# A change to a kernel

A Trainium2 kernel in raw Bass. Each change is traced through the code before it is run; then its result is given, and at the end why.

## The inputs

From the reference program:

~~~python
kernel_name = 'mk_seq_postln_d1_jaxref_r4_b520e2'
~~~

The reference program's inputs, by name, type and shape:

~~~text
L0_attn_x: float32 [2, 2048, 256]
L0_attn_Wq: float32 [256, 256]
L0_attn_Wk: float32 [256, 256]
L0_attn_Wv: float32 [256, 256]
L0_attn_u: float32 [16, 16]
L0_attn_v: float32 [16, 16]
L0_attn_Wo: float32 [256, 256]
L0_attn_bo: float32 [256]
L0_ffn_router_w: float32 [8, 256]
L0_ffn_w1_w: float32 [8, 1024, 256]
L0_ffn_w1_b: float32 [8, 1024]
L0_ffn_w2_w: float32 [8, 256, 1024]
L0_ffn_w2_b: float32 [8, 256]
L0_ffn_wg_w: float32 [8, 1024, 256]
L0_ffn_wg_b: float32 [8, 1024]
~~~

## The kernel

This version passes the check below. Parts that the changes do not touch are left out, as marked.

~~~python
from contextlib import ExitStack
import numpy as np
import concourse.bass as bass
from concourse import mybir
F32 = mybir.dt.float32
F16 = mybir.dt.float16
BF16 = mybir.dt.bfloat16
I32 = mybir.dt.int32
U32 = mybir.dt.uint32
ALU = mybir.AluOpType
ACT = mybir.ActivationFunctionType
AX = mybir.AxisListType.X
P = 128
B, S, C, H = 2, 2048, 256, 16
DK = C // H
CT = C // P
E, F = 8, 1024
FT = F // P
CH = 512
NCH = S // CH
QT = CH // P
KT = S // P
QUAD = 4
NQ = H // QUAD
NIT = B * NQ
NTOK = B * S
NT = NTOK // P
W = S + 8
BLK = 256
NBLK = NTOK * 2 // BLK + E
SCALE = 1.0 / float(DK) ** 0.5
NEG = -1.0e30
EPS = 1e-5
NSPLIT = 3 * 2 * DK
ONE_ROW = NSPLIT
BIG_ROWS = NSPLIT + 1
def constants():
    half = DK // 2
    expo = np.arange(0, DK, 2, dtype=np.float32) / np.float32(DK)
    freq = (np.float32(1.0) / np.power(np.float32(10000.0), expo).astype(np.float32)).astype(np.float64)
    tok = np.arange(S, dtype=np.float64)
    rot = np.zeros((P, 4, S), np.float32)
    for r in range(P):
        d = r % DK
        w = freq[d % half]
        for k, base in ((0, 0.0), (2, float(S))):
            ang = (tok + base) * w
            own = -np.cos(ang) if d < half else np.cos(ang)
            rot[r, k] = own
            rot[r, k + 1] = np.sin(ang)
    ang = tok[None, :] * freq[:, None]
    p = np.concatenate([np.sin(ang), np.cos(ang)], 0)
    hi = p.astype(np.float16)
    lo = (p - hi.astype(np.float64)).astype(np.float16)
    pk = np.stack([hi, lo])
    r, s = np.meshgrid(np.arange(P), np.arange(P), indexing="ij")
    gt, lt, eq = ((np.where(m, 0.0, NEG)) for m in (r > s, r < s, r == s))
    mask = np.concatenate([gt] * 4 + [lt] + [eq] * 4, 1).astype(np.float32)
    ident = np.eye(P, dtype=np.float32)
# ... lines 60 to 66 stand in the diff
        def sem(name):
            return ctx.enter_context(nc.semaphore(name))
        rot = sb("rot", [P, 4, S], F32)
        wq = sb("wq", [P, CT, C], F32)
        wqs = sb("wqs", [P, CT, C], F32)
        wk = sb("wk", [P, CT, C], F32)
        wv = sb("wv", [P, CT, C], F32)
        bias = sb("bias", [P, 3, CT], F32)
        xT = sb("xT", [P, 2, CT, CH], F32)
        stg = sb("stg", [P, 2, 8, CH], F16)
# ... lines 77 to 83 stand in the diff
        x_in = [sem(f"a_x_in{i}") for i in range(2)]
        vst_ready = sem("a_vst_ready")
        qk_ready = sem("a_qk_ready")
        v_ready = sem("a_v_ready")
        first_hi = sem("a_first_hi")
        rot_prod = sem("a_rot_prod")
        rot_sum = sem("a_rot_sum")
        rot_hi = sem("a_rot_hi")
        dve_done = sem("a_dve_done")
        pool_done = sem("a_pool_done")
# ... lines 94 to 103 stand in the diff
        @block.sync
        def _(sp):
            sp.dma_start(xT[:, 0], d["xT"][0]).then_inc(x_in[0], 16)
# ... lines 107 to 113 stand in the diff
                    nxt = b * 4 + (ch + 1) if ch < NCH - 1 else (b * 4 + 4) % 8
                    sp.dma_start(xT[:, (ch + 1) % 2], d["xT"][bass.ds(nxt, 1)].rearrange("a p t n -> p (a t) n")
                                 ).then_inc(x_in[(ch + 1) % 2], 16)
                    for ht in range(CT):
                        st = b * 8 + (2 * ch + ht)
                        row = b * C + ht * P
                        sp.wait_ge(dve_done, st + 1 + 2)
                        sp.wait_ge(pool_done, st + 1 + 2)
                        q = g["qs"].rearrange("k r n -> r k n")
                        sp.dma_start(q[bass.ds(row, P), 0:4, ch * CH + 1:(ch + 1) * CH + 1],
                                     stg[:, ht, 0:4, :]).then_inc(stored[ht], 16)
                        o = 1 if ch == 0 else 0
                        sp.dma_start(q[bass.ds(row, P), 4:6, ch * CH + o:(ch + 1) * CH],
                                     stg[:, ht, 4:6, o:]).then_inc(stored[ht], 16)
                        k = g["ks"].rearrange("k r n -> r k n")
                        sp.dma_start(k[bass.ds(row, P), :, ch * CH:(ch + 1) * CH],
                                     stg[:, ht, 6:8, :]).then_inc(stored[ht], 16)
                        sp.wait_ge(v_copied, st + 1 + 2)
                        for i in range(2):
                            tok = ch * CH + (2 * ht + i) * P
                            for_quads = g["vs"].rearrange("(a t) n -> t a n", t=S)
                            sp.dma_start(for_quads[tok:tok + P, bass.ds(b * NQ, NQ), :],
                                         vst[:, ht, i].rearrange("p (a c) n -> p a (c n)", a=NQ)
                                         ).then_inc(v_stored[ht], 16)
            for s in stored:
                sp.wait_ge(s, OUT * (B * NCH + 1))
            with nc.allow_non_contiguous_dma(reason="one column"):
                q = g["qs"]
                for dst, src in ((0, 0), (1, 1), (2, 2), (3, 3), (4, 2), (5, 3)):
                    sp.dma_start(q[dst, :, 0:1], q[src, :, S:S + 1]).then_inc(misc, 16)
# ... lines 144 to 148 left out
        def _(pe):
            pe.wait_ge(const_in, 16 * NCONST)
            with pe.Fori(0, B) as b:
                for ch in range(NCH):
                    xp = ch % 2
                    pe.wait_ge(x_in[xp], b * 32 + 16 * (ch // 2 + 1))
                    for ht in range(CT):
                        st = b * 8 + (2 * ch + ht)
                        pe.wait_ge(dve_done, st - 1 + 2)
                        pe.wait_ge(first_hi, 2 * (st - 1) + 4)
                        for n, w in enumerate((wq, wqs, wk)):
                            for ct in range(CT):
                                last = nc.tensor.matmul(pq[:, ht, n, :], w[:, ct, ht * P:(ht + 1) * P],
                                                        xT[:, xp, ct, :], start=(ct == 0), stop=(ct == CT - 1))
                        last.then_inc(qk_ready, 1)
                        pe.wait_ge(v_copied, st - 1 + 2)
                        for i in range(2):
                            for ct in range(CT):
                                t = 2 * ht + i
                                last = nc.tensor.matmul(pv[:, ht, i, :], xT[:, xp, ct, t * P:(t + 1) * P],
                                                        wv[:, ct, :], start=(ct == 0), stop=(ct == CT - 1))
# ... lines 170 to 175 stand in the diff
            act.sem_inc(v_copied, 2)
            with act.Fori(0, B) as b:
                for ch in range(NCH):
                    for ht in range(CT):
                        st = b * 8 + (2 * ch + ht)
                        use = b * 4 + ch
                        act.wait_ge(qk_ready, st + 1)
                        act.wait_ge(stored[ht], OUT * use + OUT)
                        nc.scalar.activation(stg[:, ht, 0, :], pq[:, ht, 0, :], ACT.Identity, bias=bias[:, 0, ht:ht + 1]
                                             ).then_inc(first_hi, 1)
                        nc.scalar.activation(stg[:, ht, 6, :], pq[:, ht, 2, :], ACT.Copy).then_inc(first_hi, 1)
                        act.wait_ge(v_ready, st + 1)
                        act.wait_ge(v_stored[ht], VOUT * use + VOUT)
                        nc.scalar.activation(vst[:, ht, :, :, 0:DK],
                                             pv[:, ht].rearrange("p i (h d) -> p i h d", h=H), ACT.Copy
                                             ).then_inc(v_copied, 1)
                        for n in range(2):
                            act.wait_ge(rot_sum, 2 * st + (n + 1))
                            nc.scalar.activation(stg[:, ht, 2 + 2 * n, :], turned[:, ht, n, :], ACT.Copy
                                                 ).then_inc(rot_hi, 1)
# ... lines 196 to 202 stand in the diff
            dve.wait_ge(const_in, 16 * NCONST)
            with dve.Fori(0, B) as b:
                for ch in range(NCH):
                    for ht in range(CT):
# ... lines 207 to 212 stand in the diff
                            if n == 0:
                                dve.wait_ge(first_hi, 2 * st + 1 + 4)
                            nc.vector.scalar_tensor_tensor(
                                out=prod[:, ht, n, :], in0=pq[:, ht, n % 2, :], scalar=bias[:, 1 + n % 2, ht:ht + 1],
                                in1=rot[:, n, cols], op0=ALU.add, op1=ALU.mult).then_inc(rot_prod, 1)
                        dve.wait_ge(first_hi, 2 * st + 2 + 4)
                        dve.wait_ge(stored[ht], OUT * use + OUT)
                        nc.vector.scalar_tensor_tensor(
                            out=stg[:, ht, 1, :], in0=pq[:, ht, 0, :], scalar=bias[:, 0, ht:ht + 1],
                            in1=stg[:, ht, 0, :], op0=ALU.add, op1=ALU.subtract)
                        nc.vector.tensor_tensor(stg[:, ht, 7, :], pq[:, ht, 2, :], stg[:, ht, 6, :], ALU.subtract
                                                ).then_inc(dve_done, 1)
        @block.gpsimd
        def _(pool):
            pool.sem_inc(pool_done, 2)
            for s in stored:
# ... lines 229 to 238 stand in the diff
                        st = b * 8 + (2 * ch + ht)
                        for n in range(2):
                            pool.wait_ge(rot_prod, 4 * st + (n + 3))
                            nc.gpsimd.tensor_tensor(turned[:, ht, n, :], prod[:, ht, 2 * n, :],
                                                    prod[:, ht, 2 * n + 1, :], ALU.add).then_inc(rot_sum, 1)
                        for n in range(2):
                            pool.wait_ge(rot_hi, 2 * st + (n + 1))
# ... lines 246 to 253 stand in the diff
        def sem(name):
            return ctx.enter_context(nc.semaphore(name))
        NMAX = QUAD * QT * 5
        SLOTS = NMAX + 2
        STEPS = KT + 2
        TILES = 2 * STEPS
        NM = 3
# ... lines 261 to 275 stand in the diff
        summed = sb("summed", [P, CH], F32)
        rsum = sb("rsum", [P, QT, QUAD], F32)
# ... lines 278 to 286 stand in the diff
        kexp_in = [sem(f"b_kexp_in{i}") for i in range(4)]
        scores = sem("b_scores")
        exped = sem("b_exped")
        pv_done = sem("b_pv_done")
        evacuated = sem("b_evacuated")
        slot_full = sem("b_slot_full")
# ... lines 293 to 295 left out
        LOW, HIGH, SUP = range(3)
# ... lines 297 to 308 left out
            (2, k) for k in range(TURN_LAG, LEAD)]
        def number(n, pos, last):
            if last == "before":
                return pos
            if last and n == NIT * NCH - 1:
                return len(BEFORE) + SLOTS * (n - 1) + len(entries(True, False)) + pos
# ... lines 315 to 320 stand in the diff
                row = it * 4 * DK
                k = 0
                for cls in range(3):
                    for part3, half in ((0, 0), (1, 0), (2, 1)):
                        base = 32 * part3
                        src = g["qs"][half, bass.ds(row, 4 * DK), c * CH:(c + 1) * CH]
                        sp.dma_start(qop[base:base + DK, c, cls], src.rearrange("(h r) n -> r h n", h=QUAD)
                                     ).then_inc(q_in[c], 16)
                        kind = 2 * (1 if cls == LOW else 2) + half
                        if cls != SUP:
                            src = g["qs"][kind, bass.ds(row, 4 * DK), c * CH:(c + 1) * CH]
                            sp.dma_start(qop[base + DK:base + 2 * DK, c, cls], src.rearrange("(h r) n -> r h n", h=QUAD)
                                         ).then_inc(q_in[c], 16)
                        elif c == 0:
                            src = g["qs"][2 + half, bass.ds(row, 4 * DK), 0:1]
# ... lines 336 to 373 stand in the diff
                    n = it * NCH + c
# ... lines 375 to 397 stand in the diff
        @block.tensor
        def _(pe):
            def max_tile(c, i, k, bank):
                h, qt = divmod(i, QT)
                T = c * QT + qt
                q = lambda cls: qop[0:NSPLIT, c, cls, h, qt * P:(qt + 1) * P]
                if k < 4:
                    others = [t for t in range(KT) if t != T][4 * k:4 * k + 4]
                    col = 0
                    while others:
# ... lines 408 to 412 left out
                        last = nc.tensor.matmul(bank[:, col:col + width], q(cls), kmax[0:NSPLIT, h, run[0] * P:run[0] * P + width],
                                                start=True, stop=True, skip_group_check=True)
                        col += width
                else:
                    for n, cls in enumerate((LOW, HIGH, SUP)):
                        nc.tensor.matmul(bank[:, n * P:(n + 1) * P], q(cls), kmax[0:NSPLIT, h, T * P:(T + 1) * P],
                                         start=(n == 0), stop=False, skip_group_check=True)
                    last = nc.tensor.matmul(bank[:, 0:3 * P], identb[:, :], mask[:, 3 * P:6 * P],
                                            start=False, stop=True, skip_group_check=True)
                last.then_inc(slot_full, 1)
            def score_tile(c, t, pair, buf):
                for j in range(2):
                    h = 2 * pair + j
                    out = sc_ps[:, buf, j, :]
                    q = lambda cls, a, b: qop[0:BIG_ROWS, c, cls, h, a:b]
                    k = lambda kt: kexp[0:BIG_ROWS, h, kt * P:(kt + 1) * P]
                    if t < KT:
                        split = min(max(t - c * QT, 0), QT) * P
                        if t >= (c + 1) * QT:
                            split = CH
# ... lines 433 to 436 left out
                        if split < CH:
                            last = nc.tensor.matmul(out[:, split:CH], k(t), q(LOW, split, CH), start=True,
                                                    stop=not on_diag, skip_group_check=True)
                        if on_diag:
                            last = nc.tensor.matmul(out[:, split:split + P], identb[:, :], mask[:, 4 * P:5 * P],
                                                    start=False, stop=True, skip_group_check=True)
                    else:
                        cls, m = (HIGH, 0) if t == KT else (SUP, 5)
# ... lines 445 to 447 left out
                        last = nc.tensor.matmul(out[:, :], identb[:, :], mask[:, m * P:(m + 4) * P],
                                                start=False, stop=True, skip_group_check=True)
                last.then_inc(scores, 1)
            def values(c, t):
                for n in ([None] if t < KT else range(QT)):
                    for h in range(QUAD):
                        kt = t if t < KT else c * QT + n
                        cols = slice(0, CH) if t < KT else slice(n * P, (n + 1) * P)
                        last = nc.tensor.matmul(acc[32 * h:32 * h + 32, cols], vals[:, kt, h, :],
                                                prob[:, (2 * t + h // 2) % NP, h % 2, cols],
# ... lines 458 to 463 left out
            def needs_q(it, c):
                pe.wait_ge(q_in[c], (it + 1) * 16 * q_total[c])
            def emit(it, c, n, pos, entry, last):
                if entry == "maxima":
                    pe.wait_ge(max_done, n + 2)
                    bank = take_bank(n, pos, last)
# ... lines 470 to 475 stand in the diff
                    mm.then_inc(slot_full, 1)
                else:
                    off, k = entry
                    nit, nc_ = it + (c + off) // NCH, (c + off) % NCH
                    if k == 0:
                        needs_q(nit, nc_)
                    if nc_ == 0 and k % (QT * 5) == 0:
                        pe.wait_ge(kmax_in[k // (QT * 5)], (nit + 1) * 16 * 3)
                    max_tile(nc_, k // 5, k % 5, take_bank(n, pos, last))
            def first_scores(it, c, n):
                pe.wait_ge(m_in[c], (it + 1) * 16 * 3)
                pe.wait_ge(kexp_in[0], (it + 1) * 16 * 4)
# ... lines 488 to 496 stand in the diff
            def turn(it, last):
                for c in range(NCH):
                    n = it * NCH + c
                    nit, nc_ = (it, c + 1) if c < NCH - 1 else (it + 1, 0)
                    more = not (last and c == NCH - 1)
                    seq = body_entries(c, last)
# ... lines 503 to 512 left out
                    for t in range(1, STEPS + 1):
                        if t < STEPS:
                            if t < KT and t % 4 == 0:
                                pe.wait_ge(kexp_in[t // 4], (it + 1) * 16 * 4)
# ... lines 517 to 530 left out
            turn(NIT - 1, True)
            pe.wait_ge(evacuated, NIT * NCH + 2)
            pe.wait_ge(slot_free, number(NIT * NCH - 1, 1, True) + NM)
            for qt in range(QT):
                mm = nc.tensor.transpose(mx_ps[:, 0, qt * P:(qt + 1) * P], summed[:, qt * P:(qt + 1) * P], ident[:, :])
            mm.then_inc(slot_full, 1)
        @block.scalar
# ... lines 538 to 543 stand in the diff
                    if pair == 0:
                        act.wait_ge(pv_done, n * STEPS + t - 1 + 2)
                    nc.scalar.activation(prob[:, (2 * t + pair) % NP, :, :], sc_ps[:, pair, :, :], ACT.Exp, scale=SCALE
                                         ).then_inc(exped, 1)
            exp_step(0, 0, 0)
            def turn(it, last):
                for c in range(NCH):
# ... lines 551 to 554 left out
                        exp_step((c + 1) % NCH, n + 1, 0)
                    act.wait_ge(pv_done, (n + 1) * STEPS + 2)
                    seq = body_entries(c, last)
                    act.wait_ge(slot_full, number(n, seq.index("output"), last) + 1)
                    nc.scalar.activation(summed[:, :], acc[:, :], ACT.Copy).then_inc(evacuated, 1)
            with act.Fori(0, NIT - 1) as it:
                turn(it, False)
# ... lines 562 to 573 stand in the diff
                dve.wait_ge(slot_full, num + 1)
                bank = mx_ps[:, bank_no, :].rearrange("p (a h d) -> p a h d", a=QT, d=32)
                nc.vector.reciprocal(rsum[:, :, :], bank[:, :, :, DK]).then_inc(own, 1)
                dve.wait_ge(own, links)
                nc.vector.tensor_tensor(
                    heads_out[:, c_, :, bass.ds(turn_, 1), :].rearrange("p a o (h d) -> p a (o h) d", d=DK),
                    bank[:, :, :, 0:DK], rsum[:, :, :].unsqueeze(3).to_broadcast([P, QT, QUAD, DK]), ALU.mult
                    ).then_inc(slot_free, 1)
            def drain(it, c, n, seq, last):
                for pos, entry in enumerate(seq):
# ... lines 584 to 588 left out
                    if entry == "maxima":
                        nc.vector.tensor_copy(nmaxT[:, (c + 1) % 2, :], mx_ps[0:QUAD * QT, pos % NM, 0:P]
# ... lines 591 to 595 left out
                    width = CH if k % 5 < 3 else 3 * P
# ... lines 597 to 602 left out
            def turn(it, last):
                for c in range(NCH):
                    drain(it, c, it * NCH + c, body_entries(c, last), last)
            with dve.Fori(0, NIT - 1) as it:
                turn(it, False)
            turn(NIT - 1, True)
            divide_output(NIT, 0, 0, number(NIT * NCH - 1, 1, True))
# ... lines 610 to 617 stand in the diff
    return [((0, 1), (0, 1), S - 1), ((1, P), (0, 1), 0), ((0, P), (1, QT), P - 1)]
def rows_of(t, run, start):
    (a, z), (q0, q1), _ = run
    n = (z - a) * (q1 - q0)
    return t[bass.ds(start, n)].rearrange("(q p) n -> p q n", q=q1 - q0)
def stage_norm(nc, d, g, heads_out, x1, logits):
    with ExitStack() as ctx:
        def sb(name, shape, dt):
            return ctx.enter_context(nc.sbuf_tensor(name, shape, dt))
        def sem(name):
            return ctx.enter_context(nc.semaphore(name))
        GROUPS = B * NCH
        LAG = 2
        wo = sb("wo", [P, CT, C], F32)
        rw = sb("rw", [P, CT, E], F32)
        bo = sb("bo", [P, C], F32)
        ident = sb("identc", [P, P], F32)
        xres = sb("xres", [P, 2, QT, C], F32)
        xbias = sb("xbias", [P, 2, QT, C], F32)
        headsT = sb("headsT", [P, 2, QT, CT, P], F32)
        res = sb("res", [P, 2, QT, C], F32)
# ... lines 639 to 644 left out
        y_ps = ctx.enter_context(nc.psum_tensor("y_ps", [P, QT, C], F32))
        n_ps = ctx.enter_context(nc.psum_tensor("n_ps", [P, QT, CT, P], F32))
        l_ps = ctx.enter_context(nc.psum_tensor("l_ps", [P, CH], F32))
        const_in = sem("c_const_in")
# ... lines 649 to 664 left out
        def _(sp):
            sp.dma_start(ident[:, :], d["c_ident"]).then_inc(const_in, 16)
            sp.dma_start(wo[:, :, :], d["Wo"].rearrange("(t p) n -> p t n", p=P)).then_inc(const_in, 16)
            sp.dma_start(bo[:, :], d["bo"].to_broadcast([P, C])).then_inc(const_in, 16)
            sp.dma_start(rw[:, :, :], d["rw"].rearrange("(t p) n -> p t n", p=P)).then_inc(const_in, 16)
            for m in range(GROUPS):
# ... lines 671 to 673 left out
                for run in place_rows(c):
                    (a, z), (q0, q1), row = run
                    sp.dma_start(xres[a:z, m % 2, q0:q1], rows_of(d["x"], run, b * S + row)).then_inc(x_in[m % 2], 16)
        @block.gpsimd
        def _(pool):
            pool.wait_ge(const_in, 64)
            for m in range(GROUPS):
# ... lines 681 to 684 left out
                nc.gpsimd.tensor_tensor(xbias[:, m % 2], xres[:, m % 2],
                                        bo[:, :].unsqueeze(1).to_broadcast([P, QT, C]), ALU.add).then_inc(biased, 1)
        @block.tensor
        def _(pe):
            pe.wait_ge(const_in, 64)
            for m in range(GROUPS + LAG):
                r = m - LAG
                if m < GROUPS:
# ... lines 693 to 695 left out
                    for qt in range(QT):
                        for ct in range(CT):
                            at = (1 + b * NQ + 2 * ct)
                            two = heads_out[:, c, qt, at:at + 2, :].rearrange("p a n -> p (a n)")
                            last = nc.tensor.transpose(t_ps[:, qt, ct, :], two, ident[:, :])
                    last.then_inc(headsT_ps, 1)
                if r >= 0:
# ... lines 703 to 705 left out
                    for qt in range(QT):
                        for ct in range(CT):
                            last = nc.tensor.transpose(n_ps[:, qt, ct, :], x1[:, r * QT + qt, ct * P:(ct + 1) * P], ident[:, :])
# ... lines 709 to 770 left out
def load_weights(eng, d, w, e, par):
    for n, name in enumerate(("wg", "w1")):
        eng.dma_start(w["raw"][:, par, n].rearrange("p (t f) -> p t f", t=CT),
                      d[name][bass.ds(e, 1)].rearrange("a (t p) f -> p (a t) f", p=P)).then_inc(w["in"][par], 16)
    eng.dma_start(w["raw"][:, par, 2].rearrange("p (t n) -> p t n", t=FT),
                  d["w2"][bass.ds(e, 1)].rearrange("a (t p) n -> p (a t) n", p=P)).then_inc(w["in"][par], 16)
def stage_route(nc, d, g, w, x1, logits, gates, slots, bounds):
    with ExitStack() as ctx:
        def sb(name, shape, dt):
            return ctx.enter_context(nc.sbuf_tensor(name, shape, dt))
        def sem(name):
            return ctx.enter_context(nc.semaphore(name))
        full = [P, NT, E]
        order = sb("order", full, F32)
        before = sb("before", [P, P], F32)
# ... lines 786 to 790 left out
        both = sb("both", full, F32)
# ... lines 792 to 800 left out
        const_in = sem("d_const_in")
# ... lines 802 to 810 left out
        def _(sp):
            sp.dma_start(order[:, :, :].rearrange("p t e -> p (t e)"), d["c_order"]).then_inc(const_in, 16)
            sp.dma_start(before[:, :], d["c_before"]).then_inc(const_in, 16)
        @block.scalar
        def _(act):
# ... lines 816 to 820 left out
            for n in range(3):
                last = nc.scalar.activation(w["half"][:, 0, n, 0, :], w["raw"][:, 0, n, :], ACT.Copy)
# ... lines 823 to 830 left out
        def _(dve):
# ... lines 832 to 836 left out
            def wide(ap):
                return ap.unsqueeze(2).to_broadcast(full)
# ... lines 839 to 846 left out
            dve.wait_ge(const_in, 32)
# ... lines 848 to 866 left out
            link(V.tensor_scalar(need[:, :], run[:, a, NT - 1], float(BLK - 1), None, ALU.add))
            link(V.tensor_copy(needi[:, :], need[:, :]))
            link(V.tensor_single_scalar(needi[:, :], needi[:, :], BLK.bit_length() - 1, ALU.arith_shift_right))
# ... lines 870 to 882 left out
            link(V.scalar_tensor_tensor(out=rank[:, :, :], in0=need[:, :].unsqueeze(1).to_broadcast(full),
                                        scalar=float(BLK), in1=rank[:, :, :], op0=ALU.mult, op1=ALU.add))
# ... lines 885 to 890 left out
            for n in range(3):
                last = V.tensor_tensor(w["half"][:, 0, n, 1, :], w["raw"][:, 0, n, :], w["half"][:, 0, n, 0, :], ALU.subtract)
            last.then_inc(w["low"], 1)
        @block.gpsimd
        def _(pool):
            for k in range(2):
                pool.wait_ge(placed, k + 1)
                for t in range(NT):
                    pool.indirect_dma_start(out=g["xs"], out_offset=bass.IndirectOffsetOnAxis(ap=slots[:, k, t:t + 1], axis=0),
                                            in_=x1[:, t, :], in_offset=None).then_inc(sent, 16)
            pool.wait_ge(sent, 16 * 2 * NT)
def stage_experts(nc, d, g, w, bounds):
    with ExitStack() as ctx:
        def sb(name, shape, dt):
            return ctx.enter_context(nc.sbuf_tensor(name, shape, dt))
        def sem(name):
            return ctx.enter_context(nc.semaphore(name))
        raw, wh, w_in, w_high, w_low = w["raw"], w["half"], w["in"], w["high"], w["low"]
        ball = sb("ball", [P, 2, E, FT], F32)
        bcur = sb("bcur", [P, 2, 2, FT], F32)
        b2 = sb("b2", [P, E, C], F32)
        ident = sb("idente", [P, P], F32)
        xin = sb("xin", [P, 2, C], F32)
        xh = sb("xh", [P, 2, CT, BLK], F16)
        act_out = sb("act_out", [P, 4, BLK], F32)
        hid = sb("hid", [P, 4, BLK], F32)
        hh = sb("hh", [P, FT, 2, BLK], F16)
        yout = sb("yout", [P, 2, C], F32)
        gu = ctx.enter_context(nc.psum_tensor("gu", [P, 4, 2, BLK], F32))
        y_ps = ctx.enter_context(nc.psum_tensor("ye_ps", [P, 2, C], F32))
        x_ps = ctx.enter_context(nc.psum_tensor("xe_ps", [P, CT, BLK], F32))
        const_in = sem("e_const_in")
# ... lines 923 to 939 left out
        def span(eng, e):
            lo = eng.value_load(bounds[0:1, bass.ds(e, 1)], min_val=0, max_val=NBLK - 1)
            hi = eng.value_load(bounds[0:1, bass.ds(e + E, 1)], min_val=1, max_val=NBLK)
            return lo, hi
        @block.sync
        def _(sp):
            def load_x(blk):
                sp.dma_start(xin[:, :, :], g["xs"][bass.ds(blk * BLK, BLK)].rearrange("(i p) n -> p i n", p=P)
                             ).then_inc(x_in, 16)
            sp.dma_start(ident[:, :], d["c_ident"]).then_inc(const_in, 16)
            load_x(0)
            sp.dma_start(ball[:, 0], d["bg"]).then_inc(const_in, 16)
            sp.dma_start(ball[:, 1], d["b1"]).then_inc(const_in, 16)
            sp.dma_start(b2[:, :, :].rearrange("p e n -> p (e n)"), d["b2"].to_broadcast([P, E * C])).then_inc(const_in, 16)
            sp.wait_ge(x_turned, 1)
            load_x(1)
            with sp.Fori(0, E // 2) as pair:
                for par in range(2):
                    lo, hi = span(sp, pair * 2 + par)
                    with sp.Fori(lo, hi) as blk:
# ... lines 960 to 962 left out
                        sp.dma_start(g["ys"][bass.ds(blk * BLK, BLK)].rearrange("(i p) n -> p i n", p=P), yout[:, :, :]
# ... lines 964 to 970 left out
        def _(pe):
            def turn_x(blk):
                pe.wait_ge(x_in, blk * 16 + 16)
                pe.wait_ge(x_low, blk + 1)
                for i in range(2):
                    for ct in range(CT):
                        last = nc.tensor.transpose(x_ps[:, ct, i * P:(i + 1) * P], xin[:, i, ct * P:(ct + 1) * P], ident[:, :])
# ... lines 978 to 990 left out
            def down_product(blk, f, par):
# ... lines 992 to 994 left out
                for i in range(2):
                    for k, (wp, hp) in enumerate(PARTS):
                        last = nc.tensor.matmul(y_ps[:, i, :], hh[:, f, hp, i * P:(i + 1) * P],
                                                wh[:, par, 2, wp, f * C:(f + 1) * C],
# ... lines 999 to 1001 left out
            pe.wait_ge(const_in, 64)
# ... lines 1003 to 1060 left out
        def _(dve):
# ... lines 1062 to 1069 left out
            dve.wait_ge(const_in, 64)
            turned_low(0)
            with dve.Fori(0, E // 2) as pair:
                for par in range(2):
                    e = pair * 2 + par
                    lo, hi = span(dve, e)
                    nc.vector.tensor_copy(bcur[:, par], ball[:, :, bass.ds(e, 1), :].rearrange("p k a f -> p k (a f)")
# ... lines 1077 to 1079 left out
                    with dve.Fori(lo, hi) as blk:
# ... lines 1081 to 1093 left out
                        nc.vector.tensor_tensor(yout[:, :, :], y_ps[:, :, :],
                                                b2[:, bass.ds(e, 1), :].to_broadcast([P, 2, C]), ALU.add).then_inc(y_ready, 1)
def stage_combine(nc, d, g, x1, gates, slots, out):
    with ExitStack() as ctx:
        def sb(name, shape, dt):
            return ctx.enter_context(nc.sbuf_tensor(name, shape, dt))
        def sem(name):
            return ctx.enter_context(nc.semaphore(name))
        ya = sb("ya", [P, NT, C], F32)
        yb = sb("yb", [P, NT, C], F32)
# ... lines 1104 to 1115 left out
        def _(pool):
            for t in range(NT):
                for k, y in enumerate((ya, yb)):
                    pool.indirect_dma_start(out=y[:, t, :], out_offset=None, in_=g["ys"],
                                            in_offset=bass.IndirectOffsetOnAxis(ap=slots[:, k, t:t + 1], axis=0)
                                            ).then_inc(got[t // QT], 16)
        @block.vector
        def _(dve):
            for m in range(B * NCH):
                tiles = range(m * QT, (m + 1) * QT)
                some = slice(m * QT, (m + 1) * QT)
# ... lines 1127 to 1151 left out
        def _(act):
            for m in range(B * NCH):
                some = slice(m * QT, (m + 1) * QT)
# ... lines 1155 to 1157 left out
        def _(sp):
            n = 0
            for m in range(B * NCH):
                b, c = divmod(m, NCH)
                sp.wait_ge(normed, m + 1)
                for run in place_rows(c):
                    (a, z), (q0, q1), row = run
                    sp.dma_start(rows_of(out, run, b * S + row), ya[a:z, m * QT + q0:m * QT + q1, :]).then_inc(out_done, 16)
                    n += 1
            sp.wait_ge(out_done, 16 * n)
def build(nc, d, out):
    g = scratch(nc)
# ... lines 1170 to 1183 stand in the diff
                "raw": inner.enter_context(nc.sbuf_tensor("raw", [P, 2, 3, CT * F], F32)),
                "half": inner.enter_context(nc.sbuf_tensor("half", [P, 2, 3, 2, CT * F], F16)),
                "in": [inner.enter_context(nc.semaphore(f"w_in{i}")) for i in range(2)],
                "high": inner.enter_context(nc.semaphore("w_high")),
                "low": inner.enter_context(nc.semaphore("w_low")),
            }
# ... lines 1190 to 1192 left out
def layouts(i):
    swap = np.arange(C).reshape(H, 2, DK // 2)[:, ::-1].reshape(C)
    x = np.ascontiguousarray(i["L0_attn_x"]).reshape(NTOK, C)
    cols = lambda a: a.reshape(CT, P).T
    u, v = i["L0_attn_u"].reshape(C), i["L0_attn_v"].reshape(C)
    out = {
        "x": x,
        "xT": x.reshape(B * NCH, CH, CT, P).transpose(0, 3, 2, 1),
        "Wq": i["L0_attn_Wq"], "Wqs": i["L0_attn_Wq"][:, swap], "Wk": i["L0_attn_Wk"], "Wv": i["L0_attn_Wv"],
        "Wo": i["L0_attn_Wo"], "bo": i["L0_attn_bo"].reshape(1, C),
        "uv": np.stack([cols(u), cols(v), cols(v[swap])], 1),
# ... lines 1204 to 1207 left out
        "b2": i["L0_ffn_w2_b"].reshape(1, E * C),
# ... lines 1209 to 1211 left out
def scratch(nc, kind="Internal"):
    shapes = {"qs": ((6, B * C, W), F16), "ks": ((2, B * C, S), F16), "vs": ((B * NQ * S, P), F32),
              "xs": (((NBLK + 2) * BLK, C), F32), "ys": ((NBLK * BLK, C), F32)}
    return {k: nc.dram_tensor(f"scratch_{k}", s, dt, kind=kind).ap() for k, (s, dt) in shapes.items()}
def kernel(**inputs):
# ... lines 1217 to 1220 left out
    d = {k[3:]: nc.dram_tensor(k, a.shape, mybir.dt.from_np(a.dtype), kind="ExternalInput").ap() for k, a in arrays.items()}
    out = nc.dram_tensor("out", (NTOK, C), F32, kind="ExternalOutput").ap()
    build(nc, d, out)
    r = run_bass_kernel_spmd(nc, [arrays], core_ids=[0])
    return r.results[0]["out"].reshape(B, S, C)
~~~

## The check

Each version is built for the chip and then run in the instruction-level simulator with its race detector on. The run must end, and the outputs must be finite and agree with the reference within bounds. A version can fail by a data race, a semaphore race, a deadlock, NaN or inf, wrong values, a read of memory that it has not written, or a refusal by the build. The simulator fills memory that was never written with NaN and refuses most reads of bytes that still belong to an earlier tile.

## Change 1, to the kernel above

~~~diff
--- before.py
+++ after.py
@@ -60,7 +60,7 @@
     before = (r < s).astype(np.float32)
     order = np.tile(np.arange(E, 0, -1, dtype=np.float32), (P, NT))
     return {"c_rot": rot, "c_pk": pk, "c_mask": mask, "c_ident": ident, "c_before": before, "c_order": order}
-def stage_project(nc, d, g):
+def stage_project(nc, d, g, ops):
     with ExitStack() as ctx:
         def sb(name, shape, dt):
             return ctx.enter_context(nc.sbuf_tensor(name, shape, dt))
@@ -77,7 +77,6 @@
         vst = sb("vst", [P, 2, 2, H, 32], F32)
         prod = sb("prod", [P, 2, 4, CH], F32)
         turned = sb("turned", [P, 2, 2, CH], F32)
-        zero = sb("zero", [P, 4 * C], F32)
         pq = ctx.enter_context(nc.psum_tensor("pq", [P, 2, 3, CH], F32))
         pv = ctx.enter_context(nc.psum_tensor("pv", [P, 2, 2, C], F32))
         const_in = sem("a_const_in")
@@ -94,10 +93,11 @@
         v_copied = sem("a_v_copied")
         stored = [sem(f"a_stored{i}") for i in range(2)]
         v_stored = [sem(f"a_v_stored{i}") for i in range(2)]
-        zeroed = sem("a_zeroed")
-        zeros_out = sem("a_zeros_out")
+        rot_in = [sem(f"a_rot_in{i}") for i in range(NCH)]
+        ops_in = sem("a_ops_in")
+        ops_set = sem("a_ops_set")
         misc = sem("a_misc")
-        NCONST = 6
+        NCONST = 5
         OUT = 3 * 16
         VOUT = 2 * 16
         block = ctx.enter_context(nc.Block())
@@ -107,7 +107,9 @@
             for t, s in ((wq, "Wq"), (wqs, "Wqs"), (wk, "Wk"), (wv, "Wv")):
                 sp.dma_start(t[:, :, :], d[s].rearrange("(t p) n -> p t n", p=P)).then_inc(const_in, 16)
             sp.dma_start(bias[:, :, :], d["uv"]).then_inc(const_in, 16)
-            sp.dma_start(rot[:, :, :], d["c_rot"]).then_inc(const_in, 16)
+            for ch in range(NCH):
+                cols = slice(ch * CH, (ch + 1) * CH)
+                sp.dma_start(rot[:, :, cols], d["c_rot"][:, :, cols]).then_inc(rot_in[ch], 16)
             with sp.Fori(0, B) as b:
                 for ch in range(NCH):
                     sp.wait_ge(v_ready, b * 8 + 2 * ch + 1)
@@ -170,6 +172,12 @@
                         last.then_inc(v_ready, 1)
         @block.scalar
         def _(act):
+            act.dma_start(ops["ident"][:, :], d["c_ident"]).then_inc(ops_in, 16)
+            act.dma_start(ops["maskf"][:, :], d["c_mask"]).then_inc(ops_in, 16)
+            for t in (ops["kmax"], ops["kexp"]):
+                for part3, half in ((0, 0), (1, 1), (2, 0)):
+                    act.dma_start(t[32 * part3 + DK:32 * part3 + 2 * DK], d["c_pk"][half:half + 1].rearrange("a r n -> r a n")
+                                  .to_broadcast([DK, QUAD, S])).then_inc(ops_in, 16)
             act.wait_ge(const_in, 16 * NCONST)
             act.wait_ge(vst_ready, 2)
             act.sem_inc(first_hi, 4)
@@ -196,7 +204,6 @@
         @block.vector
         def _(dve):
             nc.vector.memset(vst[:, :, :, :, :], 0.0).then_inc(vst_ready, 1)
-            nc.vector.memset(zero[:, :], 0.0).then_inc(zeroed, 1)
             dve.wait_ge(vst_ready, 1)
             nc.vector.memset(vst[:, :, :, :, DK:DK + 1], 1.0).then_inc(vst_ready, 1)
             dve.sem_inc(dve_done, 2)
@@ -207,6 +214,8 @@
                         st = b * 8 + (2 * ch + ht)
                         use = b * 4 + ch
                         cols = slice(ch * CH, (ch + 1) * CH)
+                        if ht == 0:
+                            dve.wait_ge(rot_in[ch], 16)
                         dve.wait_ge(qk_ready, st + 1)
                         dve.wait_ge(pool_done, st - 1 + 2)
                         for n in (1, 3, 0, 2):
@@ -229,10 +238,11 @@
                 pool.sem_inc(s, OUT)
             for s in v_stored:
                 pool.sem_inc(s, VOUT)
-            pool.wait_ge(zeroed, 1)
-            for t, r0 in ((g["xs"], 0), (g["ys"], NTOK * 2)):
-                for r in range(r0, t.shape[0], P * 4):
-                    pool.dma_start(t[r:r + P * 4].rearrange("(p a) n -> p (a n)", p=P), zero[:, :]).then_inc(zeros_out, 16)
+            nc.gpsimd.memset(ops["kexp"][ONE_ROW:ONE_ROW + 1], 1.0).then_inc(ops_set, 1)
+            pool.wait_ge(ops_set, 1)
+            pool.wait_ge(ops_in, 16 * 8)
+            nc.gpsimd.tensor_copy(ops["mask"][:, :], ops["maskf"][:, :]).then_inc(ops_set, 1)
+            nc.gpsimd.tensor_copy(ops["identb"][:, :], ops["ident"][:, :]).then_inc(ops_set, 1)
             with pool.Fori(0, B) as b:
                 for ch in range(NCH):
                     for ht in range(CT):
@@ -246,8 +256,8 @@
                             last = nc.gpsimd.tensor_tensor(stg[:, ht, 3 + 2 * n, :], turned[:, ht, n, :],
                                                            stg[:, ht, 2 + 2 * n, :], ALU.subtract)
                         last.then_inc(pool_done, 1)
-            pool.wait_ge(zeros_out, 16 * (((NBLK + 2) * BLK + NBLK * BLK - NTOK * 2) // (P * 4)))
-def stage_attention(nc, d, g, heads_out):
+            pool.wait_ge(ops_set, 3)
+def stage_attention(nc, d, g, ops, heads_out):
     with ExitStack() as ctx:
         def sb(name, shape, dt):
             return ctx.enter_context(nc.sbuf_tensor(name, shape, dt))
@@ -261,15 +271,11 @@
         LEAD, TURN_LAG, OUT_AT = 25, 5, 3
         assert len(range(NMAX)) + 2 == SLOTS and (NMAX + LEAD) % NM == (SLOTS - 1) % NM
         NP = 4
-        kmax = sb("kmax", [P, QUAD, S], F16)
-        kexp = sb("kexp", [P, QUAD, S], F16)
+        kmax, kexp, ident, identb, mask = (ops[k] for k in ("kmax", "kexp", "ident", "identb", "mask"))
         qop = sb("qop", [P, NCH, 3, QUAD, CH], F16)
         vals = sb("vals", [P, KT, QUAD, 32], F32)
         prob = sb("prob", [P, NP, 2, CH], F32)
-        ident = sb("ident", [P, P], F32)
-        identb = sb("identb", [P, P], BF16)
-        maskf = sb("maskf", [P, 9 * P], F32)
-        mask = sb("mask", [P, 9 * P], BF16)
+        zero = sb("zero", [P, 4 * C], F32)
         part = sb("part", [P, QUAD * QT, 5], F32)
         nmax = sb("nmax", [P, QUAD * QT], F32)
         nmaxT = sb("nmaxT", [QUAD * QT, 2, P], F16)
@@ -278,9 +284,9 @@
         sc_ps = ctx.enter_context(nc.psum_tensor("sc_ps", [P, 2, 2, CH], F32))
         mx_ps = ctx.enter_context(nc.psum_tensor("mx_ps", [P, NM, CH], F32))
         acc = ctx.enter_context(nc.psum_tensor("acc", [P, CH], F32))
-        const_in = sem("b_const_in")
-        const_cast = sem("b_const_cast")
         cleared = sem("b_cleared")
+        filled = sem("b_filled")
+        zeros_out = sem("b_zeros_out")
         q_in = [sem(f"b_q_in{i}") for i in range(NCH)]
         m_in = [sem(f"b_m_in{i}") for i in range(NCH)]
         kmax_in = [sem(f"b_kmax_in{i}") for i in range(QUAD)]
@@ -315,6 +321,19 @@
             return len(BEFORE) + SLOTS * n + pos
         def body_entries(c, last):
             return entries(not (last and c == NCH - 1), not (last and c >= NCH - 2))
+        def load_kmax(eng, it, h):
+            for part3, half in ((0, 0), (1, 1), (2, 0)):
+                eng.dma_start(kmax[32 * part3:32 * part3 + DK, h], g["ks"][half, bass.ds(it * 4 * DK + h * DK, DK)]
+                             ).then_inc(kmax_in[h], 16)
+        def load_kexp(eng, it, s):
+            cols = slice(s * CH, (s + 1) * CH)
+            for part3, half in ((0, 0), (1, 1), (2, 0)):
+                src = g["ks"][half, bass.ds(it * 4 * DK, 4 * DK), cols]
+                eng.dma_start(kexp[32 * part3:32 * part3 + DK, :, cols], src.rearrange("(h r) n -> r h n", h=QUAD)
+                             ).then_inc(kexp_in[s], 16)
+            eng.dma_start(vals[:, 4 * s:4 * s + 4].rearrange("p k h d -> p k (h d)"),
+                         g["vs"][bass.ds(it * S + s * CH, CH)].rearrange("(k p) n -> p k n", p=P)
+                         ).then_inc(kexp_in[s], 16)
         @block.sync
         def _(sp):
             def load_q(it, c):
@@ -336,38 +355,14 @@
                             with nc.allow_non_contiguous_dma(reason="place 0 alone"):
                                 sp.dma_start(qop[base + DK:base + 2 * DK, c, cls, :, 0:1],
                                              src.rearrange("(h r) n -> r h n", h=QUAD)).then_inc(q_in[c], 16)
-            def load_kmax(it, h):
-                for part3, half in ((0, 0), (1, 1), (2, 0)):
-                    sp.dma_start(kmax[32 * part3:32 * part3 + DK, h], g["ks"][half, bass.ds(it * 4 * DK + h * DK, DK)]
-                                 ).then_inc(kmax_in[h], 16)
-            def load_kexp(it, s):
-                cols = slice(s * CH, (s + 1) * CH)
-                for part3, half in ((0, 0), (1, 1), (2, 0)):
-                    src = g["ks"][half, bass.ds(it * 4 * DK, 4 * DK), cols]
-                    sp.dma_start(kexp[32 * part3:32 * part3 + DK, :, cols], src.rearrange("(h r) n -> r h n", h=QUAD)
-                                 ).then_inc(kexp_in[s], 16)
-                sp.dma_start(vals[:, 4 * s:4 * s + 4].rearrange("p k h d -> p k (h d)"),
-                             g["vs"][bass.ds(it * S + s * CH, CH)].rearrange("(k p) n -> p k n", p=P)
-                             ).then_inc(kexp_in[s], 16)
             def send_max(c, turned):
                 sp.wait_ge(slot_free, turned + 1 + NM)
                 for cls in range(3):
                     sp.dma_start(qop[ONE_ROW:ONE_ROW + 1, c, cls].rearrange("o h (q n) -> o (h q) n", q=QT),
                                  nmaxT[:, c % 2, :]).then_inc(m_in[c], 16)
-            sp.dma_start(ident[:, :], d["c_ident"]).then_inc(const_in, 16)
-            sp.dma_start(maskf[:, :], d["c_mask"]).then_inc(const_in, 16)
-            sp.wait_ge(cleared, 4)
-            for t in (kmax, kexp):
-                for h in range(QUAD):
-                    for part3, half in ((0, 0), (1, 1), (2, 0)):
-                        sp.dma_start(t[32 * part3 + DK:32 * part3 + 2 * DK, h], d["c_pk"][half]).then_inc(const_in, 16)
-            load_q(0, 0)
-            for h in range(QUAD):
-                load_kmax(0, h)
-            for s in range(4):
-                load_kexp(0, s)
-            load_q(0, 1)
-            load_q(0, 2)
+            for c in range(3):
+                sp.wait_ge(cleared, c + 1)
+                load_q(0, c)
             send_max(0, BEFORE.index("maxima"))
             def turn(it, last):
                 for c in range(NCH):
@@ -375,23 +370,25 @@
                     seq = body_entries(c, last)
                     if c < 1 or not last:
                         sp.wait_ge(evacuated, n + 2)
+                        if c == 0:
+                            sp.wait_ge(cleared, NCH)
                         load_q(it + (c + 3) // NCH, (c + 3) % NCH)
                     if c == 2 and not last:
                         for h in (1, 2, 3):
                             sp.wait_ge(slot_full, number(n, seq.index((1, (h + 1) * QT * 5 - 1)), last) + 1)
-                            load_kmax(it + 1, h)
+                            load_kmax(sp, it + 1, h)
                     if c == 3 and not last:
                         for s in range(3):
                             sp.wait_ge(pv_done, n * STEPS + 4 * s + 4 + 2)
-                            load_kexp(it + 1, s)
+                            load_kexp(sp, it + 1, s)
                     if "maxima" in seq:
                         send_max((c + 1) % NCH, number(n, seq.index("maxima"), last))
                     if c == 1 and not last:
                         sp.wait_ge(slot_full, number(n, seq.index((2, QT * 5 - 1)), last) + 1)
-                        load_kmax(it + 1, 0)
+                        load_kmax(sp, it + 1, 0)
                     if c == 3 and not last:
                         sp.wait_ge(pv_done, n * STEPS + STEPS + 2)
-                        load_kexp(it + 1, 3)
+                        load_kexp(sp, it + 1, 3)
             with sp.Fori(0, NIT - 1) as it:
                 turn(it, False)
             turn(NIT - 1, True)
@@ -470,6 +467,7 @@
                     nc.tensor.transpose(bank[0:QUAD * QT, 0:P], nmax[:, :], ident[:, :]).then_inc(slot_full, 1)
                 elif entry == "output":
                     pe.wait_ge(evacuated, n + 2)
+                    pe.wait_ge(filled, 1)
                     bank = take_bank(n, pos, last)
                     for qt in range(QT):
                         mm = nc.tensor.transpose(bank[:, qt * P:(qt + 1) * P], summed[:, qt * P:(qt + 1) * P], ident[:, :])
@@ -488,9 +486,6 @@
                 for pair in range(2):
                     pe.wait_ge(exped, n * TILES + pair + 1)
                     score_tile(c, 0, pair, pair)
-            pe.wait_ge(const_in, 16 * (2 + 2 * QUAD * 3))
-            pe.wait_ge(const_cast, 2)
-            pe.wait_ge(cleared, 4)
             for pos, entry in enumerate(BEFORE):
                 emit(-1, NCH - 1, -1, pos, entry, "before")
             first_scores(0, 0, 0)
@@ -538,6 +533,10 @@
         def _(act):
             act.sem_inc(exped, 2)
             act.sem_inc(evacuated, 2)
+            for h in range(QUAD):
+                load_kmax(act, 0, h)
+            for s in range(4):
+                load_kexp(act, 0, s)
             def exp_step(c, n, t):
                 for pair in range(2):
                     act.wait_ge(scores, n * TILES + 2 * t + pair + 1)
@@ -562,12 +561,8 @@
             turn(NIT - 1, True)
         @block.vector
         def _(dve):
-            nc.vector.memset(summed[:, :], 1.0).then_inc(cleared, 1)
-            nc.vector.memset(kexp[ONE_ROW:ONE_ROW + 1], 1.0).then_inc(cleared, 1)
             dve.sem_inc(slot_free, NM)
-            dve.wait_ge(const_in, 16 * (2 + 2 * QUAD * 3))
-            nc.vector.tensor_copy(mask[:, :], maskf[:, :]).then_inc(const_cast, 1)
-            nc.vector.tensor_copy(identb[:, :], ident[:, :]).then_inc(const_cast, 1)
+            nc.vector.memset(summed[:, :], 1.0).then_inc(filled, 1)
             def divide_output(it, c, bank_no, num):
                 links = it * NCH + c + 1
                 turn_, c_ = (it + 1, c - 1) if c else (it, NCH - 1)
@@ -610,8 +605,16 @@
         @block.gpsimd
         def _(pool):
             pool.sem_inc(pv_done, 2)
-            nc.gpsimd.memset(qop[0:NSPLIT, 0:2, SUP], 0.0).then_inc(cleared, 1)
-            nc.gpsimd.memset(qop[0:NSPLIT, 2:4, SUP], 0.0).then_inc(cleared, 1)
+            for c in range(NCH):
+                nc.gpsimd.memset(qop[0:NSPLIT, c, SUP], 0.0).then_inc(cleared, 1)
+            nc.gpsimd.memset(zero[:, :], 0.0).then_inc(cleared, 1)
+            pool.wait_ge(cleared, NCH + 1)
+            zeros = 0
+            for t, r0 in ((g["xs"], 0), (g["ys"], NTOK * 2)):
+                for r in range(r0, t.shape[0], P * 4):
+                    pool.dma_start(t[r:r + P * 4].rearrange("(p a) n -> p (a n)", p=P), zero[:, :]).then_inc(zeros_out, 16)
+                    zeros += 1
+            pool.wait_ge(zeros_out, 16 * zeros)
 def place_rows(c):
     if c:
         return [((0, P), (0, QT), c * CH - 1)]
@@ -1170,14 +1173,19 @@
     with ExitStack() as ctx:
         def sb(name, shape, dt):
             return ctx.enter_context(nc.sbuf_tensor(name, shape, dt))
+        ops = {
+            "kmax": sb("kmax", [P, QUAD, S], F16), "kexp": sb("kexp", [P, QUAD, S], F16),
+            "ident": sb("ident", [P, P], F32), "identb": sb("identb", [P, P], BF16),
+            "maskf": sb("maskf", [P, 9 * P], F32), "mask": sb("mask", [P, 9 * P], BF16),
+        }
+        stage_project(nc, d, g, ops)
         x1 = sb("x1", [P, NT, C], F32)
         logits = sb("logits", [P, NT, E], F32)
         gates = sb("gates", [P, 2, NT], F32)
         slots = sb("slots", [P, 2, NT], U32)
         bounds = sb("bounds", [P, 2 * E], I32)
         with nc.sbuf_tensor("heads_out", [P, NCH, QT, NIT + 1, QUAD * DK], F32) as heads_out:
-            stage_project(nc, d, g)
-            stage_attention(nc, d, g, heads_out)
+            stage_attention(nc, d, g, ops, heads_out)
             stage_norm(nc, d, g, heads_out, x1, logits)
         with ExitStack() as inner:
             w = {
~~~

### Trace

1. The hunks, in order.
- `stage_project` takes `ops`; `zero`, `zeroed`, `zeros_out` leave it; new `rot_in[0..3]`, `ops_in`, `ops_set`; `NCONST` 6 to 5.
- `rot` is loaded in four column chunks on `rot_in[ch]`.
- ACT in project issues 8 DMAs on `ops_in`: `ident`, `maskf`, and pk rows of `kmax` and `kexp` by broadcast.
- DVE in project waits `rot_in[ch]` at `ht == 0`.
- Pool in project: memset of `kexp` row 96, casts to `mask` and `identb`, final wait `ops_set >= 3`; the zero fill leaves.
- Attention: `kmax`, `kexp`, `ident`, `identb`, `mask` come from `ops`; `zero` arrives; `const_in`, `const_cast` go; `filled`, `zeros_out` are new.
- `load_kmax`, `load_kexp` take an engine; turn 0 loads go to ACT; SP waits `cleared` per chunk.
- PE loses three opening waits and gains `filled >= 1` at "output".
- Pool clears `qop` SUP per chunk, then zero-fills `xs` and `ys`.
- `build`: `ops` is allocated first, on the outer `ctx`; `x1` and the rest are allocated after `stage_project`.

2. `const_in` in project. Increments: four weights and `bias`, 5 × 16 = 80, equal to `16 * NCONST`. `rot` is read only by DVE (`in1=rot[:, n, cols]`), after `dve.wait_ge(rot_in[ch], 16)`. Each chunk has its own semaphore with one DMA; on trip b = 1 the value is still 16 and the wait passes. No count can be met by a different DMA.

3. `ops_in`. `ident`, `maskf`, then 2 × 3 pk loads: 8 × 16 = 128, the single wait is `16 * 8`, the full total. Is the broadcast legal? The source is `[16, 1, 2048]` widened to `[16, 4, 2048]` with step 0 in the middle dim; the Trainium skill, DMA: Bandwidth & Descriptors, says a source may repeat, while a destination must name each element once. The destination rows 16–31, 48–63, 80–95 are named once. Source fp16, destination fp16, so no cast on the ACT queue.

4. `ops_set`. The memset of `kexp[96:97]` gives 1; the row is disjoint from the pk rows. The two `tensor_copy` casts follow `ops_in >= 128`, have SBUF operands only, and bring the count to 3; `pool.wait_ge(ops_set, 3)` ends the block. The two copies touch different tensors. Their neighbours before, the `sem_inc` of `stored` and `v_stored`, still come first, so ACT and DVE are not held up.

5. Removed PE waits. `const_in`, `const_cast`, `cleared >= 4` covered `ident`, `mask`, `identb`, pk rows, the ones row, `summed`, and `qop` SUP. The first five are now complete before project's Pool stream ends. Order across stages rests on the end of `nc.Block()`, whose builder code is not printed. `summed` is covered by `pe.wait_ge(filled, 1)` before its transposes; ACT's write of `summed` follows `slot_full` of that "output" entry. `qop` SUP is read by PE after `q_in[c]`, and the loads behind it wait on `cleared`.

6. `cleared`. Pool increments 1, 2, 3, 4 for chunks 0..3, then 5 for `zero`. SP waits `c + 1` before `load_q(0, c)` for c = 0, 1, 2, and 4 before `load_q(0, 3)` at it = 0, c = 0. Can `cleared >= 1` be met by a later memset? All increments come from one queue; the four memsets span the same partitions 0–95, so each core does them in its own order. A memset on the same partitions cannot finish on all cores before the earlier one. For later `it` the wait on 4 is already met. `zero` is read by DMA after `cleared >= 5`.

7. ACT's turn 0 loads. 3 DMAs per `kmax_in[h]`, 4 per `kexp_in[s]`, matching PE's `(nit + 1) * 16 * 3` and `(it + 1) * 16 * 4`. Rows 0–15, 32–47, 64–79 have no other writer at that time. SP's loads for it + 1 wait on `slot_full` or `pv_done`, which follow PE's reads of turn 0.

8. Zero fill. `xs`: 42 × 256 = 10752 rows, 21 DMAs of 512; `ys` from 8192 to 10240, 4 DMAs. Pool waits for 16 × 25 = 400. First use of `xs` is in `stage_route`, two blocks later.

9. SBUF space. The Trainium skill, SBUF — State Buffer, gives 224 KiB active and about 208 KiB (212992 bytes) usable per partition. `ops` per partition: 16384 + 16384 + 512 + 256 + 4608 + 2304 = 40448 bytes. It is entered on `build`'s outer `ctx`, so it lives to the end of `build`. The persistent set `x1` 32768, `logits` 1024, `gates` 256, `slots` 256, `bounds` 64 is 34368.
- Project: `rot` 32768, weights 8192, `xT` 8192, `stg` 16384, `vst` 8192, `prod` 16384, `turned` 8192, `bias` 24: 98328, plus 40448 = 138776. Fits.
- Attention: the same six tensors as before, plus `zero` 4096. `qop` 49152, `vals` 8192, `prob` 16384, `summed` 2048, small tensors about 1000, `heads_out` 4 × 4 × 9 × 64 × 4 = 36864, 34368, 40448, 4096: about 192600. Fits.
- Norm: 34368 + 36864 + 40448 + printed tensors about 36400, about 148000 with unseen tensors on top.

10. Experts. `raw`: 2 × 3 × 2048 × 4 = 49152. `half`: 2 × 3 × 2 × 2048 × 2 = 49152. Stage tensors: `ball` 512, `bcur` 128, `b2` 8192, `idente` 512, `xin` 2048, `xh` 2048, `act_out` 4096, `hid` 4096, `hh` 8192, `yout` 2048: 31872. Before the change: 34368 + 98304 + 31872 = 164544. After: 204992. Against about 208 KiB this leaves about 7,800 bytes; all SBUF declarations of this stage are printed ahead of the PSUM ones. It fits.

11. Route. 34368 + 98304 + 40448 = 173120, leaving about 39,700. `order` and `both` take 1024 each, `before` 512. Lines 786–800 hold the other tensors and are left out; fourteen lines of tensors of `full` size come to about 14 KiB, and exhausting the remainder would need far more.

12. Combine. `ya`, `yb` take 65536; with 34368 and 40448 that is 140352. Does `w` stay live here? With `w`, the passing code would hold 164544 − 31872 + 65536 = 198208, which fits, and the new total would be 238656, over even 229376. Lines 1190–1192 are three lines for three calls, route, experts, combine; the indentation is left out. `stage_combine(nc, d, g, x1, gates, slots, out)` takes no `w`, and `inner` exists to close `w` early, which points to the call standing outside.

13. Weighing. No printed line leaves an access unordered, and every count meets its total. The riskiest new access is PE's read of `qop` SUP with the `cleared >= 4` wait gone; it is closed by `sp.wait_ge(cleared, c + 1)` and `sp.wait_ge(cleared, NCH)` ahead of the loads counted on `q_in`. The remaining doubts are a build refusal: the margin of about 7,800 bytes in the experts stage and the unseen placement of `stage_combine`. The forecast is a pass.

Verdict before the run: it passes the check (chance of passing: 66 in 100).

### Result

The version passed the check.

## Why change 1 passed

A near version failed with a data race:

~~~text
RaceCondition: Serialization hazard (Pool instruction with Q7 core 0 writing SBUF partitions 96-111 then Pool instruction with Q7 core 6 writing SBUF partitions 96-111): the earlier instruction is Pool instruction #5 and engine Pool is only synchronized with Pool instructions through #4 when the current instruction issues; two Q7 cores both reading, or both writing, the same 16 SBUF partitions at the same time can corrupt data and hang the Pool engine (seen on trn2 hardware). Make the Pool engine wait for the earlier instruction's completion before it issues the current one.
Earlier instruction:
[cut]
~~~

From that version to this one:

~~~diff
--- before.py
+++ after.py
@@ -240,4 +240,5 @@
                 pool.sem_inc(s, VOUT)
             nc.gpsimd.memset(ops["kexp"][ONE_ROW:ONE_ROW + 1], 1.0).then_inc(ops_set, 1)
+            pool.wait_ge(ops_set, 1)
             pool.wait_ge(ops_in, 16 * 8)
             nc.gpsimd.tensor_copy(ops["mask"][:, :], ops["maskf"][:, :]).then_inc(ops_set, 1)
~~~

The tightest place is the new Pool sequence in `stage_project`: `nc.gpsimd.memset(ops["kexp"][ONE_ROW:ONE_ROW + 1], 1.0)`, then the casts into `ops["mask"]` and `ops["identb"]`. `ONE_ROW` is 96, so the memset writes one partition. The casts span all 128 partitions, and Q7 core 6 owns 96-111.

The rule comes from the message: two Q7 cores both writing the same 16 partitions at once can corrupt data and hang the Pool engine. It goes by partitions, so separate tensors give no protection. The message names core 0 and core 6 on partitions 96-111; the instruction text is cut, but the one line that removes the fault waits on the memset's own semaphore, so the earlier instruction is the memset, and the later one is most likely the `mask` copy, the next Pool write.

`pool.wait_ge(ops_in, 16 * 8)` counts only ACT's DMAs. `pool.wait_ge(ops_set, 1)` holds Pool until the memset completes; it is the one line the near version lacks.

The Trainium skill, GPSIMD Engine Reference, says consecutive Pool instructions are no barrier between cores. Before the change this memset ran on DVE. Chip behaviour: not run.

The trace in hindsight. The trace reached the pass without the deciding line. Step 4 cleared the memset because "the row is disjoint from the pk rows" and the casts because they "touch different tensors"; it never cites `pool.wait_ge(ops_set, 1)`, which closes the core hazard on partitions 96-111. Step 13 named `qop` SUP as riskiest instead.

Step 2 holds: each `rot_in[ch]` counts one DMA, and 80 on `const_in` is the full total of its five DMAs. Step 4 is too strong in "so ACT and DVE are not held up": ACT waits on `rot_sum` and DVE on `pool_done`, and Pool raises both in its loop only after the casts and their wait on `ops_in`. That is a delay and not a fault, since ACT issues those DMAs before its own waits.

Steps 5, 9 (norm), 11 and 12 rested on left-out lines or a guess. The build passing settles the space doubts of steps 10 to 12; the clean race run settles cross-stage order in the simulator.

To carry over. When a write to a single partition or a narrow partition range moves onto GpSimd ahead of a 128-partition Pool write, and different Q7 cores would write the same 16 partitions (here core 0 and core 6 on 96-111), check that a wait for the first instruction's completion or an explicit drain stands between them. Separate tensors do not order the Q7 cores, and here the wait on `ops_in`, which counts only DMAs that ACT issues without waiting for the memset, does not either.
